# A change to a kernel

A Trainium2 kernel in Tile. Each change is traced through the code before it is run; then its result is given, and at the end why.

## The inputs

The reference program's inputs, by name, type and shape:

~~~text
x: float32 [32, 256, 256]
ctx_1024: float32 [32, 256, 256]
L0_xattn_Wq: float32 [256, 256]
L0_xattn_Wk: float32 [256, 256]
L0_xattn_Wv: float32 [256, 256]
L1_xattn_norm1_w: float32 [256]
L1_xattn_norm1_b: float32 [256]
L1_xattn_norm2_w: float32 [256]
L1_xattn_norm2_b: float32 [256]
L1_xattn_norm3_w: float32 [256]
L1_xattn_norm3_b: float32 [256]
L1_xattn_gamma1: float32 [256]
L1_xattn_gamma2: float32 [256]
L1_xattn_fc1_w: float32 [4, 256]
L1_xattn_fc1_b: float32 [4]
L1_xattn_fc2_w: float32 [256, 4]
L1_xattn_fc2_b: float32 [256]
~~~

## The kernel

This version passes the check below.

~~~python
from contextlib import ExitStack
import concourse.bass as bass
import concourse.tile as tile
from concourse import mybir
from concourse._compat import with_exitstack
from concourse.masks import make_identity
F32 = mybir.dt.float32
I32 = mybir.dt.int32
AF = mybir.ActivationFunctionType
ALU = mybir.AluOpType
AX = mybir.AxisListType
PSUM = bass.MemoryType.PSUM
P = 128
D = 256
NC = D // P
NH = 16
DK = D // NH
FH = 4
EPS = 1e-5
QB = 4
SL = 32
@with_exitstack
def tile_xattn_seq(
    ctx: ExitStack,
    tc: tile.TileContext,
    x: bass.AP,
    mem: bass.AP,
    wq: bass.AP,
    wk_w: bass.AP,
    wv: bass.AP,
    n1w: bass.AP,
    n1b: bass.AP,
    n2w: bass.AP,
    n2b: bass.AP,
    n3w: bass.AP,
    n3b: bass.AP,
    g1: bass.AP,
    g2: bass.AP,
    fc1w: bass.AP,
    fc1b: bass.AP,
    fc2w: bass.AP,
    fc2b: bass.AP,
    out: bass.AP,
):
    nc = tc.nc
    B = x.shape[0]
    NQ = B // QB
    NT = B * NC
    TQ = QB * NC
    NM, NK = FH + 1, FH + 2
    ctx.enter_context(tc.manual_schedule())
    const = ctx.enter_context(tc.tile_pool(name="const", bufs=1))
    small = ctx.enter_context(tc.tile_pool(name="small", bufs=3))
    ps = ctx.enter_context(tc.tile_pool(name="ps", bufs=2, space=PSUM))
    l0_stage, l0_psum, ps1_stage = (ExitStack() for _ in range(3))
    wk = ctx.enter_context(tc.tile_pool(name="work", bufs=2, side="right"))
    ld = ctx.enter_context(tc.tile_pool(name="ld", bufs=4, side="right"))
    l0 = l0_stage.enter_context(tc.tile_pool(name="l0", bufs=1))
    ps0 = l0_psum.enter_context(tc.tile_pool(name="ps0", bufs=1, space=PSUM))
    def bank(tag, name):
        return ps.tile([P, NC, D], F32, tag=tag, name=name)
    x_all = const.tile([P, B, NC, D], F32)
    skip = x_all.rearrange("p b t d -> p (b t) d")
    cq_of = {}
    def by_tokens(src):
        return src.rearrange("b (p t) d -> p b t d", t=NC)
    def load_c(q, first=0, queue=nc.sync):
        if q not in cq_of:
            cq_of[q] = ld.tile([P, QB, NC, D], F32, tag="cq", name=f"cq_{q}")
        n = 1 if first else QB
        lo = q * QB + (1 if first == 2 else 0)
        hi = q * QB + (1 if first == 1 else QB)
        queue.dma_start(cq_of[q][:, lo - q * QB : hi - q * QB], by_tokens(mem[lo:hi]))
    def load_x(lo, hi):
        nc.sync.dma_start(x_all[:, lo:hi], by_tokens(x[lo:hi]))
    load_x(0, 1)
    load_c(0, 1)
    w_nat = {}
    for name, w in (("q", wq), ("k", wk_w), ("v", wv)):
        w_nat[name] = wk.tile([P, NC, D], F32, tag="e", name=f"w{name}_nat", bufs=4)
        nc.scalar.dma_start(w_nat[name], w.rearrange("(c p) d -> p c d", p=P))
    vec = l0.tile([4 * NC, P], F32)
    for i, v in enumerate((n1w, n1b, n2w, n2b)):
        nc.sync.dma_start(vec[NC * i : NC * (i + 1), :], v.rearrange("(c p) -> c p", p=P))
    fc1_nat = l0.tile([FH, D], F32)
    nc.sync.dma_start(fc1_nat, fc1w)
    load_c(0, 2)
    load_c(1)
    fc1b_bc = l0.tile([P, FH], F32)
    nc.sync.dma_start(fc1b_bc, fc1b.partition_broadcast(P))
    fc2_nat = l0.tile([P, NC, FH], F32)
    nc.sync.dma_start(fc2_nat, fc2w.rearrange("(c p) h -> p c h", p=P))
    m5 = l0.tile([NM, D], F32)
    nc.sync.dma_start(m5[FH:NM, :], fc2b.unsqueeze(0))
    k6 = l0.tile([NK, D], F32)
    nc.sync.dma_start(k6[NM:NK, :], n3b.unsqueeze(0))
    def rows(name, v, n):
        t = l0.tile([n, D], F32, name=name)
        nc.sync.dma_start(t, v.partition_broadcast(n))
        return t
    w3r, g1r, g2r = rows("w3r", n3w, NM), rows("g1r", g1, NM), rows("g2r", g2, NM)
    load_c(2)
    w2_bc = const.tile([P, D], F32)
    nc.sync.dma_start(w2_bc, n2w.partition_broadcast(P))
    tail = l0.tile([NM, D], F32)
    nc.gpsimd.memset(tail, 0.0)
    nc.sync.dma_start(tail[FH:NM, :], n3b.unsqueeze(0))
    bias2 = l0.tile([NM, D], F32)
    nc.gpsimd.memset(bias2, 0.0)
    nc.sync.dma_start(bias2[FH:NM, :], n2b.unsqueeze(0))
    load_x(1, 2 * QB)
    load_c(3)
    for q in range(2, NQ):
        load_x(q * QB, (q + 1) * QB)
    zeros = l0.tile([P, D], F32)
    nc.vector.memset(zeros, 0.0)
    idle = bank("et", "p_idle")
    for i in range(4):
        nc.tensor.matmul(idle[:, i % NC, :], zeros[:, 0:P], zeros, start=True, stop=True)
    ident = const.tile([P, P], F32)
    make_identity(nc, ident)
    wqT = l0.tile([P, NC, NH, SL], F32)
    wkT = l0.tile([P, NC, NH, SL], F32)
    nc.gpsimd.memset(wqT, 0.0)
    nc.gpsimd.memset(wkT, 0.0)
    wvT = l0.tile([P, NC, D], F32)
    v1 = l0.tile([P, NC, NH, SL], F32)
    nc.gpsimd.memset(v1, 0.0)
    nc.gpsimd.memset(v1[:, :, :, DK : DK + 1], 1.0)
    ones = l0.tile([P, P], F32)
    nc.gpsimd.memset(ones, 1.0)
    qT = l0.tile([P, 2, D], F32)
    kT = l0.tile([P, 2, D], F32)
    qmT = l0.tile([P, 2, D], F32)
    m_all = l0.tile([P, 2, NC, QB, SL], F32)
    nc.gpsimd.memset(m_all, 0.0)
    k_ones = l0.tile([P, 1], F32)
    nc.vector.tensor_reduce(
        k_ones, ident.rearrange("p (h c) -> p c h", c=SL)[:, DK, :], AX.X, ALU.add
    )
    att = const.tile([P, NC, D], F32)
    g_sl = const.tile([P, 2, NC, QB, SL], F32)
    n_all = const.tile([P, NQ, NC, QB, NM], F32)
    fc1T = const.tile([P, NC, SL], F32)
    nc.gpsimd.memset(fc1T, 0.0)
    nc.gpsimd.memset(g_sl, 0.0)
    nc.gpsimd.memset(g_sl[:, :, :, :, FH:NM], 1.0)
    def turned(src, tag, name):
        pt = bank(tag, f"pt_{name}")
        for dc in range(NC):
            for t in range(NC):
                nc.tensor.transpose(
                    pt[:, dc, t * P : (t + 1) * P], src[:, t, dc * P : (dc + 1) * P], ident
                )
        return pt
    def statistics(st, src):
        for t in range(NC):
            nc.vector.bn_stats(st[:, t, :], src[:, t, :])
    def moments(st, n, name, eng=None):
        eng = eng or nc.gpsimd
        def t(what, c=1, bufs=2):
            return small.tile([P, n, c], F32, tag=f"{what}{n}", name=f"{what}_{name}", bufs=bufs)
        sm, df, sq, v4, ve, nm = t("sm", 2), t("df"), t("sq"), t("v4"), t("ve"), t("nmean")
        rs, nmr = t("rs", 1, 3), t("nmr", 1, 3)
        eng.tensor_sub(df, st[:, :, 1:2], st[:, :, 4:5])
        eng.tensor_add(sm, st[:, :, 1:3], st[:, :, 4:6])
        eng.tensor_mul(sq, df, df)
        eng.tensor_scalar(v4, sm[:, :, 1:2], 4.0 / D, 4 * EPS, ALU.mult, ALU.add)
        eng.tensor_add(ve, v4, sq)
        nc.gpsimd.tensor_tensor(
            rs.rearrange("p n o -> p (n o)"),
            ve.rearrange("p n o -> p (n o)"),
            neg_half[:, 0:n],
            ALU.pow,
        )
        def product():
            eng.tensor_scalar(nm, sm[:, :, 0:1], -0.5, 0.0, ALU.mult, ALU.add)
            eng.tensor_mul(nmr, nm, rs)
        if eng is nc.gpsimd:
            product()
            return rs, nmr
        return rs, nmr, product
    neg_half = const.tile([P, 2 * TQ], F32)
    nc.gpsimd.memset(neg_half, -0.5)
    st_of, mc_of, mx_of = {}, {}, {}
    def st_tile(q):
        if q not in st_of:
            st_of[q] = small.tile([P, 2, QB, NC, 6], F32, tag="st", name=f"st_{q}", bufs=5)
        return st_of[q]
    def stats_c(n):
        q, b = n // QB, n % QB
        statistics(st_tile(q - 1)[:, 0, b], cq_of[q][:, b])
    def stats_x(n):
        q, b = n // QB, n % QB
        statistics(st_tile(q)[:, 1, b], x_all[:, n])
    def flat(st):
        return st.rearrange("p b t c -> p (b t) c")
    def moments_c(q):
        rn = moments(flat(st_of[q - 1][:, 0]), TQ, f"c{q}")
        for b in range(QB):
            mc_of[q * QB + b] = *rn, b * NC
    def moments_x(q, lo, hi):
        rn = moments(flat(st_of[q][:, 1, lo:hi]), (hi - lo) * NC, f"x{q}_{lo}")
        for b in range(lo, hi):
            mx_of[q * QB + b] = *rn, (b - lo) * NC
    def first_moments(lo, hi):
        q, a, b = lo // QB, lo % QB, (hi - 1) % QB + 1
        rs, nmr, product = moments(
            flat(st_of[q][:, 1, a:b]), (hi - lo) * NC, f"x{q}_{a}", nc.vector
        )
        for n in range(lo, hi):
            mx_of[n] = rs, nmr, (n - lo) * NC
        return product
    def moments_both(q):
        rn = moments(st_of[q].rearrange("p k b t c -> p (k b t) c"), 2 * TQ, f"b{q}")
        for b in range(QB):
            mc_of[(q + 1) * QB + b] = *rn, b * NC
            mx_of[q * QB + b] = *rn, TQ + b * NC
    def norm_c(n):
        rs, nmr, i = mc_of.pop(n)
        for t in range(NC):
            row = cq_of[n // QB][:, n % QB, t, :]
            nc.gpsimd.tensor_scalar(
                row, row, rs[:, i + t, :], nmr[:, i + t, :], ALU.mult, ALU.add
            )
    def norm_x(n):
        rs, nmr, i = mx_of.pop(n)
        row = x_all[:, n, 0, :]
        nc.gpsimd.tensor_scalar(row, row, rs[:, i, :], nmr[:, i, :], ALU.mult, ALU.add)
        row = x_all[:, n, 1, :]
        nc.scalar.activation(
            row, row, AF.Identity, bias=nmr[:, i + 1, :], scale=rs[:, i + 1, :]
        )
    nxT_of, nfT_of, col_of, eT_of, e_of = {}, {}, {}, {}, {}
    def turn_c(n, copy=nc.vector.tensor_copy):
        q, b = n // QB, n % QB
        if b == 0:
            nxT_of[q] = wk.tile([P, QB, NC, D], F32, tag="nxT", name=f"nxT_{q}", bufs=3)
        copy(nxT_of[q][:, b], turned(cq_of[q][:, b], "tp", f"c_{n}"))
    def by_columns(psum, name, weights, moving, copy=nc.vector.tensor_copy):
        pg = psum(f"p{name}")
        for kc in range(NC):
            for b in range(QB):
                nc.tensor.matmul(
                    pg[SL * b : SL * (b + 1), 0, :],
                    weights(kc, b),
                    moving[:, b, kc, :],
                    start=(kc == 0),
                    stop=(kc == NC - 1),
                )
        t = wk.tile([P, D], F32, tag="col", name=f"col_{name}", bufs=3)
        copy(t, pg[:, 0, :])
        return t
    def tokens_first(psum, src, name):
        pt = psum(f"pt_{name}")
        for t in range(NC):
            nc.tensor.transpose(pt[:, 0, t * P : (t + 1) * P], src[:, t * P : (t + 1) * P], ident)
        return pt[:, 0, :].rearrange("p (t b c) -> p t b c", t=NC, c=SL)
    x0T = wk.tile([P, NC, D], F32, tag="nfT", name="x0T", bufs=3)
    c0T = wk.tile([P, NC, D], F32, tag="nfT", name="c0T", bufs=3)
    nc.vector.tensor_copy(x0T, turned(x_all[:, 0], "tp", "x0"))
    def heads_apart(dst, pt, dc, copy):
        copy(dst[:, dc, :, 0:DK], pt[:, dc, :].rearrange("p (h e) -> p h e", e=DK))
    pt = turned(w_nat["q"], "tp", "wq")
    heads_apart(wqT, pt, 0, nc.vector.tensor_copy)
    heads_apart(wqT, pt, 1, nc.scalar.copy)
    nc.vector.tensor_copy(c0T, turned(cq_of[0][:, 0], "et", "c0"))
    pt = turned(w_nat["k"], "et", "wk")
    heads_apart(wkT, pt, 0, nc.scalar.copy)
    heads_apart(wkT, pt, 1, nc.vector.tensor_copy)
    def project(j):
        pp = bank("tp", f"pp_{j}")
        for i, (wt, src) in enumerate(((wqT, x0T), (wkT, c0T))):
            for dc in range(NC):
                nc.tensor.matmul(
                    pp[:, i, :],
                    wt[:, dc, 4 * j : 4 * (j + 1), :],
                    src[:, dc, :],
                    start=(dc == 0),
                    stop=(dc == NC - 1),
                )
        nc.vector.tensor_scalar_mul(qT[:, j % 2, :], pp[:, 0, :], DK**-0.5)
        nc.scalar.activation(kT[:, j % 2, :], pp[:, 1, :], AF.Identity, bias=k_ones)
    def turn_values():
        nc.scalar.copy(wvT, turned(w_nat["v"], "tp", "wv"))
    def project_values():
        pp = bank("et", "pp_v")
        for t in range(NC):
            for dc in range(NC):
                nc.tensor.matmul(
                    pp[:, t, :],
                    c0T[:, dc, t * P : (t + 1) * P],
                    wvT[:, dc, :],
                    start=(dc == 0),
                    stop=(dc == NC - 1),
                )
        for t in range(NC):
            nc.scalar.copy(v1[:, t, :, 0:DK], pp[:, t, :].rearrange("p (h e) -> p h e", e=DK))
    def pair_products(*pairs):
        for t in range(NC):
            for p, lhs, rhs, dst in pairs:
                for i in range(2):
                    r = SL * (p % 2 * 2 + i)
                    nc.tensor.matmul(
                        dst[i][:, t, :],
                        lhs[r : r + SL, t * P : (t + 1) * P],
                        rhs[r : r + SL, :],
                        start=True,
                        stop=True,
                    )
    def head_bank(tag, name):
        t = ps0.tile([P, 2, NC, D], F32, tag=tag, name=name)
        return t, [t[:, i] for i in range(2)]
    def head_queries(j):
        s0, b0 = head_bank("s0", f"sq_{2 * j}")
        odd = [bank("et", f"sq_{2 * j + 1}_{i}") for i in range(2)]
        qk = qT[:, j % 2, :], kT[:, j % 2, :]
        pair_products((2 * j, *qk, b0), (2 * j + 1, *qk, odd))
        for sc, b in ((s0, slice(0, 2)), (odd[0], 2), (odd[1], 3)):
            m = m_all[:, j % 2, :, b, DK]
            nc.vector.tensor_reduce(
                m.rearrange("p t b -> p b t") if b == slice(0, 2) else m,
                sc,
                AX.X,
                ALU.max,
                negate=True,
            )
    def head_maxima(j):
        pm = bank("tp", f"pm_{j}")
        for t in range(NC):
            nc.tensor.transpose(
                pm[:, 0, t * P : (t + 1) * P],
                m_all[:, j % 2, t].rearrange("p b c -> p (b c)"),
                ident,
            )
        nc.vector.tensor_add(qmT[:, j % 2, :], pm[:, 0, :], qT[:, j % 2, :])
    def head_keys(j):
        s1, b1 = head_bank("s1", f"sk_{2 * j}")
        s0, b0 = head_bank("s0", f"sk_{2 * j + 1}")
        kq = kT[:, j % 2, :], qmT[:, j % 2, :]
        pair_products((2 * j, *kq, b1), (2 * j + 1, *kq, b0))
        eT_of[j] = wk.tile([P, QB, NC, D], F32, tag="eTq", name=f"eT_h{j}", bufs=2)
        nc.scalar.activation(eT_of[j][:, 2:4], s0, AF.Exp)
        nc.scalar.activation(eT_of[j][:, 0:2], s1, AF.Exp)
    def tp_bank(name):
        return bank("tp", name)
    def head_values(j):
        col_of[j] = by_columns(
            tp_bank,
            f"h{j}",
            lambda kt, i: v1[:, kt, 4 * j + i, :],
            eT_of.pop(j),
            nc.scalar.copy,
        )
    def head_weighted(j):
        pa = tokens_first(tp_bank, col_of.pop(j), f"h{j}")
        rd = small.tile([P, NC, QB, 1], F32, tag="rdh", name=f"rd_h{j}")
        nc.vector.reciprocal(rd, pa[:, :, :, DK : DK + 1])
        nc.vector.tensor_mul(
            att[:, :, 4 * DK * j : 4 * DK * (j + 1)].rearrange("p t (i e) -> p t i e", e=DK),
            pa[:, :, :, 0:DK],
            rd.to_broadcast([P, NC, QB, DK]),
        )
    vecT = l0.tile([P, 4 * NC], F32)
    wq2 = const.tile([P, NC], F32)
    bq = const.tile([P, NC], F32)
    fc1b_all = const.tile([P, FH], F32)
    b1f = l0.tile([P, NC, FH], F32)
    att_scale = D**-0.5
    w1c, b1c, w2c, b2c = (vecT[:, NC * i : NC * (i + 1)] for i in range(4))
    def setup_fc1():
        pt = bank("tp", "pt_vec")
        nc.tensor.transpose(pt[:, 0, 0 : 4 * NC], vec, ident[0 : 4 * NC, 0 : 4 * NC])
        for dc in range(NC):
            nc.tensor.transpose(
                pt[:, 1, dc * FH : (dc + 1) * FH],
                fc1_nat[:, dc * P : (dc + 1) * P],
                ident[0:FH, 0:FH],
            )
        nc.vector.tensor_copy(vecT, pt[:, 0, 0 : 4 * NC])
        for dc in range(NC):
            pf = pt[:, 1, dc * FH : (dc + 1) * FH]
            nc.vector.tensor_scalar(
                fc1T[:, dc, 0:FH], pf, w1c[:, dc : dc + 1], 2.0, ALU.mult, ALU.mult
            )
            nc.vector.tensor_scalar_mul(b1f[:, dc, :], pf, b1c[:, dc : dc + 1])
    def setup_queries():
        w1s = l0.tile([P, NC], F32)
        nc.gpsimd.tensor_scalar(w1s, w1c, 2 * att_scale, 0.0, ALU.mult, ALU.add)
        nc.gpsimd.tensor_mul(bq, b2c, w1s)
        nc.gpsimd.tensor_mul(wq2, w2c, w1s)
        nc.gpsimd.tensor_scalar(wq2, wq2, 2.0, 0.0, ALU.mult, ALU.add)
        nc.gpsimd.tensor_scalar(w2_bc, w2_bc, 2.0, 0.0, ALU.mult, ALU.add)
        pb = bank("tp", "p_b1f")
        for dc in range(NC):
            nc.tensor.matmul(
                pb[:, 0, 0:FH], ones, b1f[:, dc, :], start=(dc == 0), stop=(dc == NC - 1)
            )
        nc.vector.tensor_add(fc1b_all, pb[:, 0, 0:FH], fc1b_bc)
    m5c = l0.tile([NM, D], F32)
    m5_sum = l0.tile([NM, 1], F32)
    m5_nmean = l0.tile([NM, 1], F32)
    def setup_m():
        pt = bank("tp", "pt_m5")
        for dc in range(NC):
            nc.tensor.transpose(pt[0:FH, 0, dc * P : (dc + 1) * P], fc2_nat[:, dc, :], ident)
        nc.vector.tensor_copy(m5[0:FH, :], pt[0:FH, 0, :])
        nc.vector.tensor_reduce(m5_sum, m5, AX.X, ALU.add)
        nc.vector.tensor_scalar(m5_nmean, m5_sum, -1.0 / D, 0.0, ALU.mult, ALU.add)
        nc.vector.tensor_scalar(m5c, m5, m5_nmean, 0.0, ALU.add, ALU.add)
        nc.vector.tensor_mul(k6[0:NM, :], m5c, w3r)
    mkT = l0.tile([P, NC, NM + NK], F32)
    outer = l0.tile([P, NC, NM * NM + NK * NK], F32)
    gram_m = const.tile([P, 1, NM, NM], F32)
    gram_k = const.tile([P, 1, NK, NK], F32)
    def setup_outer():
        pt = bank("tp", "pt_mk")
        for dc in range(NC):
            for src, n, at in ((m5c, NM, 0), (k6, NK, NM)):
                nc.tensor.transpose(
                    pt[:, dc, at : at + n], src[:, dc * P : (dc + 1) * P], ident[0:n, 0:n]
                )
        nc.vector.tensor_copy(mkT, pt[:, :, 0 : NM + NK])
        for dc in range(NC):
            for n, at, to in ((NM, 0, 0), (NK, NM, NM * NM)):
                v = mkT[:, dc, at : at + n]
                nc.gpsimd.tensor_mul(
                    outer[:, dc, to : to + n * n].rearrange("p (i j) -> p i j", j=n),
                    v.unsqueeze(2).to_broadcast([P, n, n]),
                    v.unsqueeze(1).to_broadcast([P, n, n]),
                )
    def setup_gram():
        pg = bank("tp", "p_gram")
        for dc in range(NC):
            nc.tensor.matmul(
                pg[:, 0, 0 : NM * NM + NK * NK],
                ones,
                outer[:, dc, :],
                start=(dc == 0),
                stop=(dc == NC - 1),
            )
        nc.vector.tensor_scalar_mul(
            gram_m.rearrange("p o i j -> p (o i j)"), pg[:, 0, 0 : NM * NM], 1.0 / D
        )
        nc.vector.tensor_scalar_mul(
            gram_k.rearrange("p o i j -> p (o i j)"),
            pg[:, 0, NM * NM : NM * NM + NK * NK],
            att_scale,
        )
    w_out = const.tile([P, D], F32)
    nc.gpsimd.memset(w_out, 0.0)
    w_h = l0.tile([NM, D], F32)
    def setup_output():
        nc.vector.tensor_mul(w_h, m5, g2r)
        nc.vector.tensor_mul(g1r, g1r, g2r)
        nc.vector.tensor_mul(tail, tail, g1r)
        nc.vector.tensor_add(w_h, w_h, tail)
        nc.vector.tensor_add(w_h, w_h, bias2)
        nc.vector.tensor_mul(g1r, g1r, k6[0:NM, :])
        for j in range(QB):
            nc.sync.dma_start(w_out[SL * j : SL * j + NM, :], w_h)
            nc.sync.dma_start(w_out[SL * j + NM : SL * j + 2 * NM, :], g1r)
    on_scalar = nc.scalar.copy
    def head_step(j, behind_queries=(), behind_maxima=(), behind_keys=()):
        head_queries(j)
        for f, *args in behind_queries:
            f(*args)
        head_maxima(j)
        for f, *args in behind_maxima:
            f(*args)
        head_keys(j)
        for f, *args in behind_keys:
            f(*args)
    project(0)
    turn_values()
    head_step(
        0,
        [(project_values,), (project, 1), (stats_c, 0)],
        [(setup_fc1,), (stats_c, 1)],
        [(stats_c, 2), (stats_c, 3), (moments_c, 0), (setup_queries,)],
    )
    head_step(
        1,
        [(head_values, 0), (project, 2), (norm_c, 0), (norm_c, 1)],
        [(head_weighted, 0), (stats_c, 4)],
        [(stats_c, 5), (stats_c, 6), (norm_c, 2), (norm_c, 3)],
    )
    head_step(
        2,
        [(head_values, 1), (project, 3), (stats_c, 7), (moments_c, 1)],
        [(head_weighted, 1), (turn_c, 0, on_scalar), (setup_m,)],
        [
            (turn_c, 1, on_scalar),
            (turn_c, 2, on_scalar),
            *((norm_c, n) for n in range(4, 8)),
            (stats_c, 8),
            (setup_outer,),
        ],
    )
    head_step(
        3,
        [(head_values, 2), (turn_c, 3, on_scalar), (load_c, 4), (stats_c, 9)],
        [(head_weighted, 2), (stats_c, 10)],
        [(turn_c, 4, on_scalar), (stats_c, 11), (moments_c, 2), (turn_c, 5, on_scalar)],
    )
    head_values(3)
    setup_gram()
    setup_output()
    turn_c(6, on_scalar)
    load_c(5)
    norm_c(8)
    norm_c(9)
    stats_c(12)
    head_weighted(3)
    l0_psum.close()
    ps1 = ps1_stage.enter_context(
        tc.tile_pool(name="ps1", bufs=2, space=PSUM, reuse_waits="tile")
    )
    def sm_bank(name):
        return ps1.tile([P, NC, D], F32, tag="sm", name=name)
    def add_attention(lo, hi):
        nc.gpsimd.dma_start(
            x_all[:, lo:hi],
            att.unsqueeze(1).to_broadcast([P, hi - lo, NC, D]),
            accum_op=ALU.add,
        )
    def turn_x(n):
        px = turned(x_all[:, n], "tp", f"x_{n}")
        nfT_of[n] = wk.tile([P, NC, D], F32, tag="nfT", name=f"nfT_{n}", bufs=3)
        for dc in range(NC):
            nc.scalar.activation(
                nfT_of[n][:, dc, :],
                px[:, dc, :],
                AF.Identity,
                bias=bq[:, dc : dc + 1],
                scale=wq2[:, dc : dc + 1],
            )
    def scale_skip(n):
        nc.gpsimd.tensor_mul(
            x_all[:, n], x_all[:, n], w2_bc.unsqueeze(1).to_broadcast([P, NC, D])
        )
    def cross_scores(n):
        nxT, nfT = nxT_of[n // QB][:, n % QB], nfT_of.pop(n)
        sc = ps1.tile([P, NC, D], F32, tag="s", name=f"sc_{n}")
        for qt in range(NC):
            for dc in range(NC):
                nc.tensor.matmul(
                    sc[:, qt, :],
                    nfT[:, dc, qt * P : (qt + 1) * P],
                    nxT[:, dc, :],
                    start=(dc == 0),
                    stop=(dc == NC - 1),
                )
        def softmax():
            nm = small.tile([P, NC], F32, tag="nm", name=f"nm_{n}")
            nc.vector.tensor_reduce(nm, sc, AX.X, ALU.max, negate=True)
            e = wk.tile([P, NC, D], F32, tag="e", name=f"e_{n}", bufs=4)
            for qt in range(NC):
                nc.scalar.activation(e[:, qt, :], sc[:, qt, :], AF.Exp, bias=nm[:, qt : qt + 1])
            e_of[n] = e
        return softmax
    def cross_turned(n):
        q, b = n // QB, n % QB
        if b == 0:
            eT_of[q] = wk.tile([P, QB, NC, D], F32, tag="eTq", name=f"eTq_{q}", bufs=2)
        nc.scalar.copy(eT_of[q][:, b], turned(e_of.pop(n), "et", f"e_{n}"))
    def values(q):
        col_of[q] = by_columns(
            sm_bank,
            f"f{q}",
            lambda kc, b: fc1T[:, kc, :],
            nxT_of[q],
            nc.scalar.copy if q < 2 else nc.vector.tensor_copy,
        )
    def values_turned(q):
        g = tokens_first(sm_bank, col_of.pop(q), f"f{q}")
        nc.vector.tensor_copy(g_sl[:, q % 2, :, :, 0:FH], g[:, :, :, 0:FH])
    def cross_values(q):
        col_of[q] = by_columns(
            sm_bank if q < NQ - 1 else tp_bank, f"v{q}", lambda kc, b: g_sl[:, q % 2, kc, b, :], eT_of.pop(q)
        )
    def cross_weighted(q):
        g = tokens_first(sm_bank if q < NQ - 1 else tp_bank, col_of.pop(q), f"v{q}")
        nc.vector.tensor_copy(n_all[:, q], g[:, :, :, 0:NM])
    def add_first(n, meanwhile):
        nc.vector.tensor_add(x_all[:, n], x_all[:, n], att)
        stats_x(n)
        ends = first_moments(n, n + 1)
        meanwhile()
        ends()
    add_attention(QB, 2 * QB)
    turn_c(7, on_scalar)
    values(0)
    load_c(6)
    add_first(0, lambda: stats_c(13))
    values_turned(0)
    values(1)
    norm_x(0)
    norm_c(10)
    add_attention(2 * QB, 3 * QB)
    turn_x(0)
    add_first(1, lambda: (stats_c(14), stats_c(15)))
    values_turned(1)
    norm_x(1)
    norm_c(11)
    moments_c(3)
    l0_stage.close()
    late = ctx.enter_context(tc.tile_pool(name="late", bufs=1, reuse_waits="tile"))
    v_sl = late.tile([P, NQ, NC, QB, SL], F32)
    u_sl = late.tile([P, NQ, NC, QB, SL], F32)
    t_sl = late.tile([P, NQ, NC, QB, SL], F32)
    HQ = NQ // 2
    zeroed = [
        *((sl[:, k * HQ : (k + 1) * HQ], 0.0) for sl in (v_sl, u_sl, t_sl) for k in range(2)),
        (v_sl[:, :, :, :, FH:NM], 1.0),
        (u_sl[:, :, :, :, NM : NK + 1], 1.0),
    ]
    scaled_at = [25, 26, 26, 27, 27, 28, 29, 29, 31, 31, 32, 32, 32, 32]
    def first_step(s, between=()):
        q, b = s // QB, s % QB
        if s == 2 * QB:
            load_c(7)
        if s in (1, 3):
            add_attention((3 + s // 2) * QB, (4 + s // 2) * QB)
        elif b == 0 and 0 < q < NQ - 4:
            add_attention((q + 4) * QB, (q + 5) * QB)
        if 0 <= s - 2 < B:
            cross_turned(s - 2)
        if QB <= s and s + 3 * QB < B:
            stats_c(s + 3 * QB)
        if 2 <= s < 2 * QB:
            for n in (2 * s, 2 * s + 1):
                stats_x(n)
            if s < QB:
                first_moments(2 * s, 2 * s + 2)()
        elif s >= 2 * QB and s + 2 * QB < B:
            stats_x(s + 2 * QB)
        if s == QB + 1:
            moments_x(2, 0, QB)
        if b == QB - 1 and 3 <= q + 2 < NQ:
            if q + 3 < NQ:
                moments_both(q + 2)
            else:
                moments_x(q + 2, 0, QB)
        if QB < s < B - 1:
            turn_x(s + 1)
        for n in {0: (), 1: (), 2: (4, 5), 3: (6, 7), 4: (), 5: (8,), 6: (9, 10), 7: (11,)}.get(
            s, (s + QB,)
        ):
            if n < B:
                norm_x(n)
        if 0 < s < B - 2 * QB + 1:
            turn_c(s + 2 * QB - 1)
        if 0 < s < QB:
            norm_c(s + 3 * QB - 1)
            if s == QB - 1:
                norm_c(s + 3 * QB)
        elif 2 * QB <= s < B - 2 * QB:
            norm_c(s + 2 * QB)
        for n, at in enumerate(scaled_at):
            if s == at:
                scale_skip(n)
        if 2 * QB <= s < 2 * QB + len(zeroed):
            nc.gpsimd.memset(*zeroed[s - 2 * QB])
        if b == 2 and 1 < q < NQ:
            values_turned(q)
        if b == 1 and 1 < q < NQ:
            values(q)
        if b == 2 and 0 < q <= NQ:
            cross_values(q - 1)
        if b == 3 and 0 < q <= NQ:
            cross_weighted(q - 1)
        for f, *args in between:
            f(*args)
        if s < B:
            softmax = cross_scores(s)
            if s <= QB:
                turn_x(s + 1)
            if s < 2:
                add_first(s + 2, softmax)
                norm_x(s + 2)
            else:
                softmax()
    n_flat = n_all.rearrange("p g t b c -> p (g t b) c")
    v_flat = v_sl.rearrange("p g t b c -> p (g t b) c")
    u_flat = u_sl.rearrange("p g t b c -> p (g t b) c")
    t_flat = t_sl.rearrange("p g t b c -> p (g t b) c")
    def hidden(lo, hi):
        ts, n = slice(lo * TQ, hi * TQ), (hi - lo) * TQ
        rd = small.tile([P, n, 1], F32, tag=f"rdf{n}", name=f"rd_f{lo}", bufs=1)
        nc.vector.reciprocal(rd, n_flat[:, ts, FH:NM])
        pre = small.tile([P, n, FH], F32, tag=f"pre{n}", name=f"pre_{lo}", bufs=1)
        nc.vector.tensor_mul(pre, n_flat[:, ts, 0:FH], rd.to_broadcast([P, n, FH]))
        pre2 = small.tile([P, n, FH], F32, tag=f"pre2{n}", name=f"pre2_{lo}", bufs=1)
        nc.vector.tensor_add(pre2, pre, fc1b_all.unsqueeze(1).to_broadcast([P, n, FH]))
        return lambda: nc.scalar.activation(v_flat[:, ts, 0:FH], pre2, AF.Gelu)
    TG = 2 * TQ
    def rows_of(k):
        ts = slice(k * TG, (k + 1) * TG)
        return v_flat[:, ts, 0:NM], u_flat[:, ts, 0:NK], t_flat[:, ts, 0:NK]
    third = {}
    def times_gram(src, gram, n, name):
        w = late.tile([P, TG, n, n], F32, tag=f"w{n}", name=f"w_{name}", bufs=1)
        nc.gpsimd.tensor_mul(
            w, src.unsqueeze(2).to_broadcast([P, TG, n, n]), gram.to_broadcast([P, TG, n, n])
        )
        return w
    def third_a(k):
        third[k] = times_gram(rows_of(k)[0], gram_m, NM, f"m{k}")
    def third_b(k):
        vg = small.tile([P, TG, NM], F32, tag="vg3", name=f"vg3_{k}", bufs=2)
        nc.vector.tensor_reduce(vg, third.pop(k), AX.X, ALU.add)
        vgv = small.tile([P, TG, NM], F32, tag="vgv3", name=f"vgv3_{k}", bufs=2)
        nc.gpsimd.tensor_mul(vgv, vg, rows_of(k)[0])
        third[k] = vgv
    def third_c(k):
        v5, u6, _ = rows_of(k)
        var = small.tile([P, TG], F32, tag="var3", name=f"var3_{k}", bufs=2)
        nc.vector.tensor_reduce(var, third.pop(k), AX.X, ALU.add)
        ve = small.tile([P, TG], F32, tag="ve3", name=f"ve3_{k}", bufs=2)
        nc.gpsimd.tensor_scalar(ve, var, 0.0, EPS, ALU.max, ALU.add)
        r3 = small.tile([P, TG, 1], F32, tag="r3", name=f"r3_{k}", bufs=2)
        nc.gpsimd.tensor_tensor(
            r3.rearrange("p t o -> p (t o)"), ve, neg_half[:, 0:TG], ALU.pow
        )
        nc.gpsimd.tensor_mul(u6[:, :, 0:NM], v5, r3.to_broadcast([P, TG, NM]))
        third[k] = times_gram(u6, gram_k, NK, f"k{k}")
    def third_d(k):
        nc.vector.tensor_reduce(rows_of(k)[2], third.pop(k), AX.X, ALU.add)
    ut_of, vt_of, pvt_of = {}, {}, {}
    def slots_first(dst, sl):
        for t in range(NC):
            nc.tensor.transpose(
                dst[:, t * P : (t + 1) * P], sl[:, t, :, :].rearrange("p b c -> p (b c)"), ident
            )
    def turn_u(g, copy=nc.scalar.copy):
        pt = bank("tp", f"pt_u{g}")
        slots_first(pt[:, 0, :], u_sl[:, g])
        slots_first(pt[:, 1, :], t_sl[:, g])
        ut_of[g] = late.tile([P, NC, D], F32, tag="ut", name=f"ut_{g}", bufs=3)
        copy(ut_of[g], pt)
    def turn(what, sl, g, copy=nc.scalar.copy):
        pt = bank("tp", f"pt_{what}{g}")
        slots_first(pt[:, 0, :], sl[:, g])
        vt_of[what, g] = late.tile([P, D], F32, tag=f"{what}t", name=f"{what}t_{g}", bufs=2)
        copy(vt_of[what, g], pt[:, 0, :])
    def turn_v(g, copy=nc.scalar.copy):
        turn("v", v_sl, g, copy)
    def turn_t(g, copy=nc.scalar.copy):
        turn("t", t_sl, g, copy)
    def by_queries(p, dst):
        ut = ut_of[p // 2]
        return p, ut[:, 1, :], ut[:, 0, :], dst
    def by_keys(p, dst):
        return p, ut_of[p // 2][:, 0, :], vt_of["t", p // 2], dst
    def to_output(p, dst):
        return p, vt_of["v", p // 2], w_out, dst
    def self_values(g):
        pvt_of[g] = by_columns(
            tp_bank, f"u{g}", lambda kt, b: u_sl[:, g, kt, b, :], eT_of.pop(NQ + g), nc.scalar.copy
        )
    def self_weighted(g):
        pvt = pvt_of.pop(g)
        pt = bank("tp", f"pt_a{g}")
        for t in range(NC):
            nc.tensor.transpose(pt[:, 0, t * P : (t + 1) * P], pvt[:, t * P : (t + 1) * P], ident)
        return pt[:, 0, :].rearrange("p (n c) -> p n c", c=SL)
    def divide(g, pa):
        rd = small.tile([P, TQ, 1], F32, tag="rd2", name=f"rd2_{g}")
        nc.vector.reciprocal(rd, pa[:, :, NM : NM + 1])
        nc.vector.tensor_mul(
            v_flat[:, g * TQ : (g + 1) * TQ, NM : 2 * NM],
            pa[:, :, 0:NM],
            rd.to_broadcast([P, TQ, NM]),
        )
    def two_banks(name):
        return [sm_bank(f"{name}_{i}") for i in range(2)]
    def early_scores(p):
        sc = two_banks(f"sc0_{p}")
        pair_products(by_queries(p, sc))
        for i in range(2):
            nc.vector.tensor_reduce(
                t_sl[:, p // 2, :, p % 2 * 2 + i, NK], sc[i], AX.X, ALU.max, negate=True
            )
    def early_weights(p):
        sc = two_banks(f"sc1_{p}")
        pair_products(by_keys(p, sc))
        if p % 2 == 0:
            eT_of[NQ + p // 2] = ld.tile([P, QB, NC, D], F32, tag="cq", name=f"eT2_{p // 2}")
        for i in range(2):
            nc.scalar.activation(eT_of[NQ + p // 2][:, p % 2 * 2 + i], sc[i], AF.Exp)
    gelu_of = {}
    def hide(lo, hi):
        gelu_of[lo] = hidden(lo, hi)
    def activate(lo):
        gelu_of.pop(lo)()
    by_vector = nc.vector.tensor_copy
    between = {
        20: [(hide, 0, 4)],
        28: [(turn_t, 0, by_vector), (hide, 4, 6)],
        29: [(early_weights, 0)],
        30: [(early_weights, 1), (turn_t, 1, by_vector)],
        31: [(self_values, 0)],
    }
    beside = {
        20: [(activate, 0), (third_a, 0)],
        21: [(third_b, 0), (third_a, 1)],
        22: [(third_c, 0), (third_b, 1)],
        24: [(third_d, 0), (third_c, 1)],
        25: [(turn_u, 0, by_vector)],
        26: [(third_d, 1), (early_scores, 0), (turn_u, 1, by_vector)],
        27: [(early_scores, 1)],
        28: [(activate, 4), (third_a, 2), (early_scores, 2)],
        29: [(third_b, 2), (early_scores, 3), (turn_u, 2, by_vector)],
        30: [(third_c, 2), (early_scores, 4)],
        31: [(early_scores, 5), (turn_u, 3, by_vector), (third_d, 2)],
    }
    for s in range(B):
        first_step(s, between.get(s, ()))
        for f, *args in beside.get(s, ()):
            f(*args)
    ps1_stage.close()
    ps2 = ctx.enter_context(tc.tile_pool(name="ps2", bufs=1, space=PSUM, reuse_waits="tile"))
    def pair_bank(tag, name):
        t = ps2.tile([P, 2, NC, D], F32, tag=tag, name=name)
        return t, [t[:, i] for i in range(2)]
    def scores_max(p, sc):
        b = p % 2 * 2
        nc.vector.tensor_reduce(
            t_sl[:, p // 2, :, b : b + 2, NK].rearrange("p t b -> p b t"),
            sc,
            AX.X,
            ALU.max,
            negate=True,
        )
    def weights(p, sc):
        if p % 2 == 0:
            eT_of[NQ + p // 2] = ld.tile([P, QB, NC, D], F32, tag="cq", name=f"eT2_{p // 2}")
        b = p % 2 * 2
        nc.scalar.activation(eT_of[NQ + p // 2][:, b : b + 2], sc, AF.Exp)
    def out_banks(p):
        return [bank("et", f"po_{p}_{i}") for i in range(2)]
    def output(p, po):
        if isinstance(po, list):
            for i in range(2):
                n = 2 * p + i
                nc.vector.tensor_add(x_all[:, n], po[i], x_all[:, n])
        else:
            xs = x_all[:, 2 * p : 2 * p + 2]
            nc.vector.tensor_add(xs, po, xs)
        nc.sync.dma_start(by_tokens(out[2 * p : 2 * p + 2]), x_all[:, 2 * p : 2 * p + 2])
    first_step(B)
    first_step(B + 1)
    sc, banks = pair_bank("s1", "sc1_2")
    pair_products(by_keys(2, banks))
    weights(2, sc)
    first_step(B + 2)
    pa = self_weighted(0)
    divide(0, pa)
    for j in range(3, NQ):
        turn_t(j - 1)
        sc0, b0 = pair_bank("s0", f"sc0_{2 * j}")
        sc1, b1 = pair_bank("s1", f"sc1_{2 * j - 3}")
        pair_products(by_queries(2 * j, b0), by_keys(2 * j - 3, b1))
        if j == 3:
            first_step(B + 3)
            hide(6, 8)
            activate(6)
            third_a(3)
        scores_max(2 * j, sc0)
        turn_v(j - 3, by_vector if j == 3 else nc.scalar.copy)
        weights(2 * j - 3, sc1)
        if j + 1 < NQ:
            turn_u(j + 1)
        po = out_banks(2 * j - 6)
        sc0, b0 = pair_bank("s0", f"sc0_{2 * j + 1}")
        pair_products(to_output(2 * j - 6, po), by_queries(2 * j + 1, b0))
        if j < NQ - 1:
            output(2 * j - 6, po)
            scores_max(2 * j + 1, sc0)
        else:
            scores_max(2 * j + 1, sc0)
            output(2 * j - 6, po)
        self_values(j - 2)
        if j == NQ - 1:
            break
        if j == 3:
            third_b(3)
        if j == 4:
            third_d(3)
        sc1, b1 = pair_bank("s1", f"sc1_{2 * j - 2}")
        po = out_banks(2 * j - 5)
        pair_products(by_keys(2 * j - 2, b1), to_output(2 * j - 5, po))
        weights(2 * j - 2, sc1)
        pa = self_weighted(j - 2)
        output(2 * j - 5, po)
        divide(j - 2, pa)
        if j == 3:
            third_c(3)
        done = len(scaled_at) + max(3 * (j - 3), 4 * (j - 3) - 2)
        for n in range(done, min(done + (3 if j < 5 else 4), B)):
            scale_skip(n)
    for n in range(len(scaled_at) + 14, B):
        scale_skip(n)
    g = NQ - 1
    sc1, b1 = pair_bank("s1", f"sc1_{2 * g - 2}")
    pair_products(by_keys(2 * g - 2, b1))
    weights(2 * g - 2, sc1)
    turn_t(g)
    sc0, b0 = pair_bank("s0", f"sc1_{2 * g - 1}")
    pair_products(by_keys(2 * g - 1, b0))
    pa = self_weighted(g - 2)
    weights(2 * g - 1, sc0)
    divide(g - 2, pa)
    sc1, b1 = pair_bank("s1", f"sc1_{2 * g}")
    po = out_banks(2 * g - 5)
    pair_products(by_keys(2 * g, b1), to_output(2 * g - 5, po))
    output(2 * g - 5, po)
    turn_v(g - 2)
    weights(2 * g, sc1)
    self_values(g - 1)
    sc0, b0 = pair_bank("s0", f"sc1_{2 * g + 1}")
    po = out_banks(2 * g - 4)
    pair_products(by_keys(2 * g + 1, b0), to_output(2 * g - 4, po))
    weights(2 * g + 1, sc0)
    pa = self_weighted(g - 1)
    divide(g - 1, pa)
    output(2 * g - 4, po)
    po1, b1 = pair_bank("s1", f"po_{2 * g - 3}")
    pair_products(to_output(2 * g - 3, b1))
    turn_v(g - 1)
    output(2 * g - 3, po1)
    self_values(g)
    po = out_banks(2 * g - 2)
    po1, b1 = pair_bank("s0", f"po_{2 * g - 1}")
    pair_products(to_output(2 * g - 2, po), to_output(2 * g - 1, b1))
    pa = self_weighted(g)
    divide(g, pa)
    output(2 * g - 2, po)
    turn_v(g)
    output(2 * g - 1, po1)
    po = out_banks(2 * g)
    po1, b1 = pair_bank("s1", f"po_{2 * g + 1}")
    pair_products(to_output(2 * g, po), to_output(2 * g + 1, b1))
    output(2 * g, po)
    output(2 * g + 1, po1)
_INS = [
    "x",
    "ctx_1024",
    "L0_xattn_Wq",
    "L0_xattn_Wk",
    "L0_xattn_Wv",
    "L1_xattn_norm1_w",
    "L1_xattn_norm1_b",
    "L1_xattn_norm2_w",
    "L1_xattn_norm2_b",
    "L1_xattn_norm3_w",
    "L1_xattn_norm3_b",
    "L1_xattn_gamma1",
    "L1_xattn_gamma2",
    "L1_xattn_fc1_w",
    "L1_xattn_fc1_b",
    "L1_xattn_fc2_w",
    "L1_xattn_fc2_b",
]
_OUTS = [((32, 256, 256), "float32")]
def kernel(**inputs):
    import numpy as _np
    import concourse.bacc as _bacc
    import concourse.tile as _tile
    from concourse import mybir as _mybir
    from concourse.bass_utils import run_bass_kernel_spmd as _run
    nc = _bacc.Bacc("TRN2", target_bir_lowering=False, num_devices=1)
    arrays, args = {}, []
    for name in _INS:
        a = _np.ascontiguousarray(inputs[name])
        arrays[f"in_{name}_dram"] = a
        args.append(
            nc.dram_tensor(
                f"in_{name}_dram", a.shape, _mybir.dt.from_np(a.dtype), kind="ExternalInput"
            ).ap()
        )
    for i, (shape, dtype) in enumerate(_OUTS):
        dt = _mybir.dt.from_np(_np.dtype(dtype))
        args.append(nc.dram_tensor(f"out_{i}_dram", shape, dt, kind="ExternalOutput").ap())
    with _tile.TileContext(nc) as tc:
        tile_xattn_seq(tc, *args)
    r = _run(nc, [arrays], core_ids=[0])
    got = tuple(r.results[0][f"out_{i}_dram"] for i in range(len(_OUTS)))
    return got[0]
~~~

## The check

Each version is built for the chip and then run in the instruction-level simulator with its race detector on. The run must end, and the outputs must be finite and agree with the reference within bounds. A version can fail by a data race, a semaphore race, a deadlock, NaN or inf, wrong values, a read of memory that it has not written, or a refusal by the build. The simulator fills memory that was never written with NaN and refuses most reads of bytes that still belong to an earlier tile. Tile gives a tile its slot at its first write; tiles of one tag take their slots in the order in which the code first writes them, while other ready work may be reordered; a deadlock over slots is found when the kernel is built.

## Change 1, to the kernel above

~~~diff
--- before.py
+++ after.py
@@ -90,22 +90,22 @@
     nc.sync.dma_start(fc1b_bc, fc1b.partition_broadcast(P))
     fc2_nat = l0.tile([P, NC, FH], F32)
     nc.sync.dma_start(fc2_nat, fc2w.rearrange("(c p) h -> p c h", p=P))
-    m5 = l0.tile([NM, D], F32)
+    m5 = const.tile([NM, D], F32)
     nc.sync.dma_start(m5[FH:NM, :], fc2b.unsqueeze(0))
-    k6 = l0.tile([NK, D], F32)
+    k6 = const.tile([NK, D], F32)
     nc.sync.dma_start(k6[NM:NK, :], n3b.unsqueeze(0))
     def rows(name, v, n):
-        t = l0.tile([n, D], F32, name=name)
+        t = (l0 if name == "w3r" else const).tile([n, D], F32, name=name)
         nc.sync.dma_start(t, v.partition_broadcast(n))
         return t
     w3r, g1r, g2r = rows("w3r", n3w, NM), rows("g1r", g1, NM), rows("g2r", g2, NM)
     load_c(2)
     w2_bc = const.tile([P, D], F32)
     nc.sync.dma_start(w2_bc, n2w.partition_broadcast(P))
-    tail = l0.tile([NM, D], F32)
+    tail = const.tile([NM, D], F32)
     nc.gpsimd.memset(tail, 0.0)
     nc.sync.dma_start(tail[FH:NM, :], n3b.unsqueeze(0))
-    bias2 = l0.tile([NM, D], F32)
+    bias2 = const.tile([NM, D], F32)
     nc.gpsimd.memset(bias2, 0.0)
     nc.sync.dma_start(bias2[FH:NM, :], n2b.unsqueeze(0))
     load_x(1, 2 * QB)
@@ -208,9 +208,12 @@
         rs, nmr, product = moments(
             flat(st_of[q][:, 1, a:b]), (hi - lo) * NC, f"x{q}_{a}", nc.vector
         )
-        for n in range(lo, hi):
-            mx_of[n] = rs, nmr, (n - lo) * NC
-        return product
+        def ends():
+            product()
+            for n in range(lo, hi):
+                mx_of[n] = rs, nmr, (n - lo) * NC
+                norm_x(n)
+        return ends
     def moments_both(q):
         rn = moments(st_of[q].rearrange("p k b t c -> p (k b t) c"), 2 * TQ, f"b{q}")
         for b in range(QB):
@@ -235,7 +238,7 @@
     def turn_c(n, copy=nc.vector.tensor_copy):
         q, b = n // QB, n % QB
         if b == 0:
-            nxT_of[q] = wk.tile([P, QB, NC, D], F32, tag="nxT", name=f"nxT_{q}", bufs=3)
+            nxT_of[q] = wk.tile([P, QB, NC, D], F32, tag="nxT", name=f"nxT_{q}", bufs=2)
         copy(nxT_of[q][:, b], turned(cq_of[q][:, b], "tp", f"c_{n}"))
     def by_columns(psum, name, weights, moving, copy=nc.vector.tensor_copy):
         pg = psum(f"p{name}")
@@ -295,7 +298,9 @@
                     stop=(dc == NC - 1),
                 )
         for t in range(NC):
-            nc.scalar.copy(v1[:, t, :, 0:DK], pp[:, t, :].rearrange("p (h e) -> p h e", e=DK))
+            nc.vector.tensor_copy(
+                v1[:, t, :, 0:DK], pp[:, t, :].rearrange("p (h e) -> p h e", e=DK)
+            )
     def pair_products(*pairs):
         for t in range(NC):
             for p, lhs, rhs, dst in pairs:
@@ -449,16 +454,15 @@
         )
     w_out = const.tile([P, D], F32)
     nc.gpsimd.memset(w_out, 0.0)
-    w_h = l0.tile([NM, D], F32)
     def setup_output():
-        nc.vector.tensor_mul(w_h, m5, g2r)
-        nc.vector.tensor_mul(g1r, g1r, g2r)
-        nc.vector.tensor_mul(tail, tail, g1r)
-        nc.vector.tensor_add(w_h, w_h, tail)
-        nc.vector.tensor_add(w_h, w_h, bias2)
-        nc.vector.tensor_mul(g1r, g1r, k6[0:NM, :])
+        nc.gpsimd.tensor_mul(g1r, g1r, g2r)
+        nc.gpsimd.tensor_mul(g2r, g2r, m5)
+        nc.gpsimd.tensor_mul(tail, tail, g1r)
+        nc.gpsimd.tensor_add(g2r, g2r, tail)
+        nc.gpsimd.tensor_add(g2r, g2r, bias2)
+        nc.gpsimd.tensor_mul(g1r, g1r, k6[0:NM, :])
         for j in range(QB):
-            nc.sync.dma_start(w_out[SL * j : SL * j + NM, :], w_h)
+            nc.sync.dma_start(w_out[SL * j : SL * j + NM, :], g2r)
             nc.sync.dma_start(w_out[SL * j + NM : SL * j + 2 * NM, :], g1r)
     on_scalar = nc.scalar.copy
     def head_step(j, behind_queries=(), behind_maxima=(), behind_keys=()):
@@ -475,42 +479,32 @@
     turn_values()
     head_step(
         0,
-        [(project_values,), (project, 1), (stats_c, 0)],
-        [(setup_fc1,), (stats_c, 1)],
-        [(stats_c, 2), (stats_c, 3), (moments_c, 0), (setup_queries,)],
+        [(project, 1), (stats_c, 0)],
+        [(setup_fc1,)],
+        [(project_values,), (stats_c, 1)],
     )
     head_step(
         1,
-        [(head_values, 0), (project, 2), (norm_c, 0), (norm_c, 1)],
-        [(head_weighted, 0), (stats_c, 4)],
-        [(stats_c, 5), (stats_c, 6), (norm_c, 2), (norm_c, 3)],
+        [(head_values, 0), (stats_c, 2), (stats_c, 3), (moments_c, 0), (project, 2)],
+        [(head_weighted, 0), (setup_queries,), *((norm_c, n) for n in range(QB))],
+        [(setup_m,), (stats_c, 4), (stats_c, 5)],
     )
     head_step(
         2,
-        [(head_values, 1), (project, 3), (stats_c, 7), (moments_c, 1)],
-        [(head_weighted, 1), (turn_c, 0, on_scalar), (setup_m,)],
-        [
-            (turn_c, 1, on_scalar),
-            (turn_c, 2, on_scalar),
-            *((norm_c, n) for n in range(4, 8)),
-            (stats_c, 8),
-            (setup_outer,),
-        ],
+        [(head_values, 1), (project, 3), (stats_c, 6)],
+        [(head_weighted, 1), (turn_c, 0, on_scalar), (setup_outer,)],
+        [(turn_c, 1), (stats_c, 7), (moments_c, 1), *((norm_c, n) for n in range(QB, 2 * QB))],
     )
     head_step(
         3,
-        [(head_values, 2), (turn_c, 3, on_scalar), (load_c, 4), (stats_c, 9)],
-        [(head_weighted, 2), (stats_c, 10)],
-        [(turn_c, 4, on_scalar), (stats_c, 11), (moments_c, 2), (turn_c, 5, on_scalar)],
+        [(head_values, 2), (turn_c, 2, on_scalar), (stats_c, 8)],
+        [(head_weighted, 2), (setup_gram,), (turn_c, 3, on_scalar), (load_c, 4)],
+        [(turn_c, 4), (stats_c, 9), (stats_c, 10), (stats_c, 11), (moments_c, 2)],
     )
     head_values(3)
-    setup_gram()
-    setup_output()
-    turn_c(6, on_scalar)
-    load_c(5)
+    turn_c(5)
     norm_c(8)
     norm_c(9)
-    stats_c(12)
     head_weighted(3)
     l0_psum.close()
     ps1 = ps1_stage.enter_context(
@@ -582,28 +576,27 @@
     def cross_weighted(q):
         g = tokens_first(sm_bank if q < NQ - 1 else tp_bank, col_of.pop(q), f"v{q}")
         nc.vector.tensor_copy(n_all[:, q], g[:, :, :, 0:NM])
-    def add_first(n, meanwhile):
+    def add_first(n):
         nc.vector.tensor_add(x_all[:, n], x_all[:, n], att)
         stats_x(n)
-        ends = first_moments(n, n + 1)
-        meanwhile()
-        ends()
     add_attention(QB, 2 * QB)
+    turn_c(6, on_scalar)
+    values(0)
+    add_first(0)
+    ends = first_moments(0, 1)
     turn_c(7, on_scalar)
-    values(0)
-    load_c(6)
-    add_first(0, lambda: stats_c(13))
+    load_c(5)
+    add_first(1)
+    ends()
     values_turned(0)
     values(1)
-    norm_x(0)
-    norm_c(10)
+    turn_x(0)
+    ends = first_moments(1, 2)
     add_attention(2 * QB, 3 * QB)
-    turn_x(0)
-    add_first(1, lambda: (stats_c(14), stats_c(15)))
+    add_first(2)
+    ends()
     values_turned(1)
-    norm_x(1)
-    norm_c(11)
-    moments_c(3)
+    ends = first_moments(2, 3)
     l0_stage.close()
     late = ctx.enter_context(tc.tile_pool(name="late", bufs=1, reuse_waits="tile"))
     v_sl = late.tile([P, NQ, NC, QB, SL], F32)
@@ -618,21 +611,25 @@
     scaled_at = [25, 26, 26, 27, 27, 28, 29, 29, 31, 31, 32, 32, 32, 32]
     def first_step(s, between=()):
         q, b = s // QB, s % QB
-        if s == 2 * QB:
-            load_c(7)
-        if s in (1, 3):
-            add_attention((3 + s // 2) * QB, (4 + s // 2) * QB)
+        if b == 0 and 2 <= q and q + 4 < NQ:
+            load_c(q + 4)
+        if s in (2, 3):
+            add_attention((s + 1) * QB, (s + 2) * QB)
         elif b == 0 and 0 < q < NQ - 4:
             add_attention((q + 4) * QB, (q + 5) * QB)
         if 0 <= s - 2 < B:
             cross_turned(s - 2)
-        if QB <= s and s + 3 * QB < B:
+        if s < QB:
             stats_c(s + 3 * QB)
         if 2 <= s < 2 * QB:
             for n in (2 * s, 2 * s + 1):
                 stats_x(n)
             if s < QB:
                 first_moments(2 * s, 2 * s + 2)()
+        if s == QB - 1:
+            moments_c(3)
+        if QB <= s and s + 3 * QB < B:
+            stats_c(s + 3 * QB)
         elif s >= 2 * QB and s + 2 * QB < B:
             stats_x(s + 2 * QB)
         if s == QB + 1:
@@ -644,18 +641,14 @@
                 moments_x(q + 2, 0, QB)
         if QB < s < B - 1:
             turn_x(s + 1)
-        for n in {0: (), 1: (), 2: (4, 5), 3: (6, 7), 4: (), 5: (8,), 6: (9, 10), 7: (11,)}.get(
-            s, (s + QB,)
-        ):
+        for n in {5: (8,), 6: (9, 10), 7: (11,)}.get(s, (s + QB,) if s > 7 else ()):
             if n < B:
                 norm_x(n)
-        if 0 < s < B - 2 * QB + 1:
-            turn_c(s + 2 * QB - 1)
-        if 0 < s < QB:
-            norm_c(s + 3 * QB - 1)
-            if s == QB - 1:
-                norm_c(s + 3 * QB)
-        elif 2 * QB <= s < B - 2 * QB:
+        if s + QB < B and s >= QB:
+            turn_c(s + QB)
+        if s in (2, 3):
+            norm_c(s + 2 * QB)
+        elif s >= QB and s + 2 * QB < B:
             norm_c(s + 2 * QB)
         for n, at in enumerate(scaled_at):
             if s == at:
@@ -676,11 +669,9 @@
             softmax = cross_scores(s)
             if s <= QB:
                 turn_x(s + 1)
-            if s < 2:
-                add_first(s + 2, softmax)
-                norm_x(s + 2)
-            else:
-                softmax()
+            if s == 0:
+                add_first(3)
+            softmax()
     n_flat = n_all.rearrange("p g t b c -> p (g t b) c")
     v_flat = v_sl.rearrange("p g t b c -> p (g t b) c")
     u_flat = u_sl.rearrange("p g t b c -> p (g t b) c")
@@ -797,6 +788,7 @@
     by_vector = nc.vector.tensor_copy
     between = {
         20: [(hide, 0, 4)],
+        24: [(setup_output,)],
         28: [(turn_t, 0, by_vector), (hide, 4, 6)],
         29: [(early_weights, 0)],
         30: [(early_weights, 1), (turn_t, 1, by_vector)],
@@ -817,6 +809,10 @@
     }
     for s in range(B):
         first_step(s, between.get(s, ()))
+        if s < 2:
+            ends()
+            if s == 0:
+                ends = first_moments(3, 4)
         for f, *args in beside.get(s, ()):
             f(*args)
     ps1_stage.close()
~~~

### Trace

1. The diff, hunk by hunk.
 - `m5`, `k6`, `g1r`, `g2r`, `tail` and `bias2` go from pool `l0` to `const`; `w3r` stays in `l0`.
 - `first_moments` returns `ends()`, which runs `product()`, fills `mx_of` and calls `norm_x`.
 - Tag `nxT` goes from `bufs=3` to `bufs=2`.
 - `project_values` copies PSUM to `v1` on the Vector engine.
 - `setup_output` drops `w_h`, builds its sum in `g2r` on gpsimd, and moves to `between[24]`.
 - The four `head_step` lists are rearranged: `project_values`, `setup_*`, `stats_c`, `norm_c`, `turn_c` and `load_c` at new places.
 - The prologue after the heads uses `add_first(n)` without `meanwhile`, and `ends` is carried into the loop.
 - `first_step`: new conditions for `load_c`, `add_attention`, `stats_c`, `moments_c(3)`, `norm_x`, `turn_c`, `norm_c`; an `elif` now has a different `if` before it.
 - The loop calls `ends()` for s=0 and s=1.

2. Does `setup_output` read dead memory at s=24? `l0_stage.close()` comes before the loop, but its operands `m5`, `k6`, `g1r`, `g2r`, `tail` and `bias2` are now in `const`, and `w_out` already was. `k6[0:NM, :]` is written in `setup_m`. The algebra: g1r becomes g1·g2, g2r becomes g2·m5, tail becomes tail·g1·g2, then g2r gains tail and bias2, and g1r is multiplied by k6. These are the old products in another order; g2r is overwritten only after its use in g1r. All operands are in SBUF, so gpsimd may take them (the Trainium skill's PSUM page bars it from PSUM only). The first reader of `w_out` is `to_output`, in the j=3 pass after the loop. Closed.

3. Does `project_values` come too late for `v1`? It runs behind `head_keys(0)`, and `head_values(0)` runs behind `head_queries(1)`. `wvT` is filled by `turn_values()` before head 0. The Vector engine may read PSUM and write SBUF. Closed by that order.

4. Does `nxT` with two slots block? Slots: q=0 in 0, q=1 in 1, q=2 in 0 again. The first write of q=2 is `turn_c(8)`. The new line is `turn_c(s + QB)` with `s >= QB`, so this is at s=4. Readers of nxT_0 are `values(0)` in the prologue and `cross_scores(0..3)`, all traced by s=3. At s=8, `turn_c(12)` takes slot 1, whose last reader is `cross_scores(7)` at s=7. The last is `turn_c(31)` at s=27. `values(q)` at s=4q+1 finds batches 4q..4q+3 turned by s=4q-1. No cycle.

5. Does a `cq` slot get reloaded too early or too late? Four slots: `load_c(4)` follows `turn_c(3)`, `load_c(5)` follows `turn_c(7)`, `load_c(6)` at s=8 follows `turn_c(11)` at s=7, `load_c(7)` at s=12 follows `turn_c(15)` at s=11. First uses are `stats_c(16)` at s=4, `stats_c(20)` at s=8, `stats_c(24)` at s=12 and `stats_c(28)` at s=16. Closed.

6. Are the keys of `mc_of` present? `moments_c(2)` gives 8..11, popped by `norm_c(8)`, `norm_c(9)` and at s=2, 3. `stats_c(12..15)` run at s=0..3 and `moments_c(3)` at s=3 gives 12..15, popped at s=4..7. `moments_both(3)` at s=7 gives 16..19 for s=8..11. Closed for keys; the contents come in step 8.

7. The prologue norms: `ends` for n=0 precedes `turn_x(0)`; for n=1 it precedes the end of s=0's predecessor work and `turn_x(1)` in s=0. `ends` for 2 runs after s=0, before `turn_x(2)` in s=1; `ends` for 3 runs after s=1, before `turn_x(3)` in s=2. At s=2 and s=3 `first_moments(2*s, 2*s + 2)()` now also normalises 4,5 and 6,7, and the dictionary no longer repeats them. The attention adds cover 12..15 at s=2, 16..19 at s=3, 20..23 at s=4, 24..27 at s=8, 28..31 at s=12. Nothing is doubled.

8. The x statistics in `first_step`: is every x batch still measured? The old `elif s >= 2 * QB and s + 2 * QB < B: stats_x(s + 2 * QB)` hung on `if 2 <= s < 2 * QB`. Now the line before it is `if QB <= s and s + 3 * QB < B: stats_c(s + 3 * QB)`, true for s=4..19. Trips: s=7 gives x 14,15 by the first block and `stats_c(19)`. s=8 takes the `if`, `stats_c(20)`, so `stats_x(16)` is skipped. s=11 skips `stats_x(19)`. s=19 skips `stats_x(27)`. Only s=20..23 reach the `elif`, giving `stats_x(28..31)`. Batches 16..27 have no other call: the first block ends at n=15 and the prologue covers 0..3.

9. Who reads those bytes? At s=11, b=3 and q=2, so `moments_both(4)` runs over `st_of[4].rearrange("p k b t c -> p (k b t) c")`, both k halves. Half 0 was written by `stats_c(20..23)` at s=8..11, since `st_tile(q - 1)` with q=5 is 4. Half 1 has no writer. `eng.tensor_sub(df, st[:, :, 1:2], st[:, :, 4:5])` on gpsimd reads it first.

10. What is in half 1? Tag `st` has five slots, first written in the order q=-1, 0, 1, 2, 3, 4 (`stats_c(0)` makes st_-1). So st_4 takes the slot of st_-1, whose x half was never written either; it holds the NaN fill. st_5, read at s=15, takes the slot of st_0, whose x half holds another tile's statistics. st_6, read at s=19, meets the same with st_1. No guard restores these calls.

11. Weighing: steps 2 to 7 close, and no build refusal or slot cycle shows. The fault of steps 8 to 10 is certain on every schedule: at s=11 the gpsimd moments read the unwritten x half of st_4. The read itself precedes any NaN in an output, so the forecast is a read of memory never written, with NaN as the way it might otherwise be named.

Verdict before the run: it reads memory that it has not written, or goes out of bounds (chance of passing: 3 in 100).

### Result

The version read memory that it had not written, or went out of bounds.

~~~text
RuntimeError: Attempt to read data for sbuf tensor st_4_1154 (id: 211) accessed memory that's partially uninitialized
~~~

## Trying a fix

Steps 8 to 10 found this: `st_4` in the message is the tile whose x half has no writer when `moments_both(4)` reads it. A repair must make `stats_x(s + 2 * QB)` independent of the new `stats_c` condition. The other `elif` chains in `first_step` drop no call.

~~~diff
--- before.py
+++ after.py
@@ -631,5 +631,5 @@
         if QB <= s and s + 3 * QB < B:
             stats_c(s + 3 * QB)
-        elif s >= 2 * QB and s + 2 * QB < B:
+        if s >= 2 * QB and s + 2 * QB < B:
             stats_x(s + 2 * QB)
         if s == QB + 1:
~~~

With a separate `if`, s=8 to 23 measure x batches 16 to 31, each before the moments at s=11, 15, 19 and 23. No tile is added, and `st_4` to `st_7` take slots whose moments were traced earlier. The remaining risk is a second fault after s=11 that the stop hid, such as in `setup_output` at s=24; its operands are in `const` and the algebra holds, so a pass is likely. Chance of passing: 92 in 100.

The patched version passed the check.

The pass confirms that separating the two conditions cures the fault, and that the early stop hid no second fault that the simulator finds; the patched version was not run on a chip. The patch changes one line, restores the twelve skipped calls and gives up no part of the change. Both conditions now hold at s=8 to 19, so one trip runs `stats_c` and `stats_x`. No other place needs mending.

## Why change 1 failed

The rule that decides the case is that a read like this one, by `tensor_sub` of SBUF bytes not written, is refused; it comes from the check's statement and the message, while the missing writer comes from the code. In the passing kernel the same `elif` hung on `if 2 <= s < 2 * QB`, false from s=8, so every trip from s=8 to 23 reached it.

A run of the failing version on a chip would give wrong values, by the code (not run): `norm_x` of batches 16 to 27 would scale by statistics formed from leftover bytes.

The trace in hindsight. The forecast was right, by the real cause. Step 8 decided it with its trip counts, and steps 9 and 10 carried it to the tile that the message names.

One detail of step 8 is false: "the prologue covers 0..3". The prologue calls `add_first(0)`, `add_first(1)` and `add_first(2)`; `add_first(3)` stands in `first_step` at s=0. The finding does not depend on it.

The pass of the patched version settles, for the simulator, the doubts closed in steps 2 to 7, since those lines are unchanged in it. No step rested on left-out lines.

To carry over. When a block is inserted or moved ahead of an `elif`, list for each loop trip which branch now runs, and check that every part of a tile that a later reader takes still has its writer.
